# A change to a kernel

A Trainium2 kernel in Tile. Each change is traced through the code before it is run; then its result is given, and at the end why.

## The inputs

The reference program's inputs, by name, type and shape:

~~~text
x: float32 [8, 256, 1024]
ctx_4096: float32 [8, 256, 1024]
L0_attn_w_qkv: float32 [1024, 1536]
L0_attn_w_o: float32 [1024, 1024]
L0_xattn_Wq: float32 [1024, 1024]
L0_xattn_bq: float32 [1024]
L0_xattn_Wk: float32 [1024, 1024]
L0_xattn_bk: float32 [1024]
L0_ffn_qweight: int32 [8, 1024, 32]
L0_ffn_lut4: float32 [1024, 16]
L0_ffn_lut8: float32 [1024, 256]
L0_ffn_bias: float32 [1024]
~~~

## The kernel

This version passes the check below. Parts that the changes do not touch are left out, as marked.

~~~python
from contextlib import ExitStack
import concourse.bass as bass
import concourse.tile as tile
from concourse import mybir
from concourse.bass import ts
from concourse.masks import make_identity
from concourse._compat import with_exitstack
F32 = mybir.dt.float32
BF16 = mybir.dt.bfloat16
I32 = mybir.dt.int32
AF = mybir.ActivationFunctionType
ALU = mybir.AluOpType
AX = mybir.AxisListType
PSUM = bass.MemoryType.PSUM
P = 128
B, S, D = 8, 256, 1024
NT = B * S // P
KC = D // P
NST = S // P
HD = 32
NKV = 8
EPS = 1e-5
EST_T = 64.0
NEG = -3.0e38
ROPE_THETA = 10000.0
def run(steps):
    for _ in steps:
        pass
@with_exitstack
def decoder_layer(
# ... lines 31 to 36 left out
    w_q: bass.AP,
    w_kv: bass.AP,
    w_o: bass.AP,
    wq: bass.AP,
    wk: bass.AP,
    wk_t: bass.AP,
    bq: bass.AP,
    bk: bass.AP,
    qweight: bass.AP,
    lut4: bass.AP,
    lut8: bass.AP,
    f_bias: bass.AP,
    rope: bass.AP,
    bit: bass.AP,
    out: bass.AP,
):
    nc = tc.nc
    const = ctx.enter_context(tc.tile_pool(name="const", bufs=1))
    small = ctx.enter_context(tc.tile_pool(name="small", bufs=4))
    dram = ctx.enter_context(tc.tile_pool(name="dram", bufs=1, space=bass.MemoryType.DRAM))
    p_tp = ctx.enter_context(tc.tile_pool(name="p_tp", bufs=2, space=PSUM))
    def bank(pool, tag, bufs=None):
        return pool.tile([P, 512], F32, tag=tag, name=tag, bufs=bufs)
    ident = const.tile([P, P], F32, name="ident")
    make_identity(nc, ident)
    eps = const.tile([P, 1], F32, name="eps")
    nc.vector.memset(eps, EPS)
    ones = const.tile([P, 1], F32, name="ones")
    nc.vector.memset(ones, 1.0)
    causal = const.tile([P, S], F32, name="causal")
    nc.gpsimd.memset(causal, 0.0)
    nc.gpsimd.affine_select(
        out=causal,
        in_=causal,
        compare_op=ALU.is_ge,
        fill=NEG,
        base=P,
        pattern=[[-1, S]],
        channel_multiplier=1,
    )
# ... lines 77 to 83 stand in the diff
    k_d = [dram.tile([P, 2, S], F32, name=f"k_d{b}") for b in range(B)]
    v_d = [dram.tile([P, NST, NKV * HD], F32, name=f"v_d{b}") for b in range(B)]
    h1_d = [dram.tile([P, D], F32, name=f"h1_d{t}") for t in range(NT)]
    h2_d = [dram.tile([P, D], F32, name=f"h2_d{t}") for t in range(NT)]
    def left_side(eng, a11, a12, a21, a22, s1, s2, s3, s4):
        eng.tensor_tensor(s1, a21, a22, ALU.add)
        eng.tensor_tensor(s2, s1, a11, ALU.subtract)
        eng.tensor_tensor(s3, a11, a21, ALU.subtract)
        eng.tensor_tensor(s4, a12, s2, ALU.subtract)
        return [None, a11, a12, s4, a22, s1, s2, s3]
    def right_side(eng, b11, b12, b21, b22, t1, t2, t3, t4):
        eng.tensor_tensor(t1, b12, b11, ALU.subtract)
        eng.tensor_tensor(t2, b22, t1, ALU.subtract)
# ... lines 97 to 110 stand in the diff
        yield
        zb = bank(pool, "z")
        product(5, zb, True)
        put(1, 1, zb)
        yield
        product(7, xb, False)
        add(1, 1, xb)
        yield
        product(3, zb, False)
        add(0, 1, zb)
        yield
        product(4, xb, False)
        put(1, 0, xb)
        yield
    def token_rows(a, w, n=512):
        def product(i, ps, start):
            for k in range(4):
                nc.tensor.matmul(
                    ps[:, :n],
                    lhsT=a[i][:, k, :],
                    rhs=w[i][:, k, :],
                    start=start and k == 0,
                    stop=k == 3,
                    skip_group_check=not start,
                )
        return product
    def weight_rows(w, t):
        def product(i, ps, start):
            for d in range(4):
                for k in range(4):
                    nc.tensor.matmul(
                        ps[:, ts(d, P)],
                        lhsT=w[i][:, k, ts(d, P)],
                        rhs=t[i][:, k, :],
                        start=start and d == 0 and k == 0,
                        stop=k == 3,
                        skip_group_check=True,
                    )
        return product
    def quads(pool, src, tag, width=512):
        t = [pool.tile([P, 4, width], F32, name=f"{tag}{i}", tag=f"{tag}{i}") for i in range(7)]
# ... lines 152 to 160 stand in the diff
        sums = (s[:, 0], s[:, 1], t[:, 1, low], s[:, 2])
        if side is left_side:
            return side(nc.gpsimd, t[:, 0, low], t[:, 0, high], t[:, 1, low], t[:, 1, high], *sums)
        return side(nc.gpsimd, t[:, 0, low], t[:, 1, low], t[:, 0, high], t[:, 1, high], *sums)
    def transpose_rows(dst, srcs):
        for i, half in ((i, half) for i in range(len(srcs)) for half in range(2)):
            ps = bank(p_tp, "tp")
            for q in range(4):
                nc.tensor.transpose(ps[:, ts(q, P)], srcs[i][:, ts(4 * half + q, P)], ident)
            to = dst[:, i, 4 * half : 4 * half + 4, :].rearrange("p k s -> p (k s)")
            if half:
                nc.vector.tensor_copy(to, ps)
            else:
                nc.scalar.copy(to, ps)
    def layernorm(tiles):
        n = len(tiles)
        mv = small.tile([P, n, 2], F32, tag="mv", name="mv")
        for i, t in enumerate(tiles):
            st = small.tile([P, 2, 6], F32, tag="st", name="st")
            for half in range(2):
                nc.vector.bn_stats(st[:, half, :], t[:, ts(half, 512)])
            nc.vector.bn_aggr(mv[:, i, :], st.rearrange("p a b -> p (a b)"))
        sd = small.tile([P, n], F32, tag="sd", name="sd")
        nc.scalar.activation(sd, mv[:, :, 1], AF.Sqrt, bias=eps)
        rs = small.tile([P, n], F32, tag="rs", name="rs")
        nc.vector.reciprocal(rs, sd)
        for i, t in enumerate(tiles):
# ... lines 188 to 296 stand in the diff
        n = HD * 4 * jn
        pairs = acc[:, :n].rearrange("p (r j i two) -> p r j i two", r=4, j=jn, two=2)
        order = "p (j r i two) -> p r j i two" if jn == 4 else "p (r j i two) -> p r j i two"
        ra = f_pool.tile([P, 512], F32, tag="ra", name="ra")
        rb = f_pool.tile([P, 512], F32, tag="rb", name="rb")
        pa, pb = (t[:, :n].rearrange(order, r=4, j=jn, two=2) for t in (ra, rb))
        cos, nsin, sin = (
            cs[:, st : st + 1, None, ts(i, 16)].to_broadcast([P, 4, jn, 16]) for i in range(3)
        )
        nc.vector.tensor_tensor(pa[..., 0], pairs[..., 0], cos, ALU.mult)
        nc.vector.tensor_tensor(pa[..., 1], pairs[..., 1], cos, ALU.mult)
# ... lines 308 to 320 stand in the diff
        q_t = [f_pool.tile([P, 4, S], F32, tag=f"q_t{jb}", name="q_t", bufs=1) for jb in range(2)]
        acc = {}
        def put_q(st, half, ps):
            acc[st, half] = f_pool.tile([P, 512], F32, tag="acc", name="acc", bufs=4)
            nc.scalar.copy(acc[st, half], ps)
            if (st, half) == (1, 0):
                finish_q(st, half)
        def add_q(st, half, ps):
            nc.vector.tensor_tensor(acc[st, half], ps, acc[st, half], ALU.add)
            finish_q(st, half)
        def finish_q(st, half):
            rotate(acc[st, half], st, 4, q_t[half][:, :, ts(st, P)])
        def put_kv(st, half, ps):
            n = NKV * HD
            if half:
                nc.scalar.copy(v[:, st, :], ps[:, :n])
                return
            acc[st] = f_pool.tile([P, 512], F32, tag="acc", name="acc", bufs=4)
            nc.scalar.copy(acc[st][:, :n], ps[:, :n])
            if st == 1:
                rotate(acc[st], st, 2, k_t[:, :, ts(st, P)])
        def add_kv(st, half, ps):
            n = NKV * HD
            to = v[:, st, :] if half else acc[st][:, :n]
            nc.vector.tensor_tensor(to, ps[:, :n], to, ALU.add)
# ... lines 346 to 469 stand in the diff
            to = tiles[st][:, ts(half, 512)]
            nc.vector.tensor_tensor(to, ps, to, ALU.add)
        yield from winograd(p2, token_rows(a, w2), add, add)
        layernorm(tiles)
# ... lines 474 to 510 stand in the diff
            bias = wkq[:, 4 * dh : 4 * dh + 4, None].to_broadcast([P, 4, P])
            nc.vector.tensor_tensor(to, ps.rearrange("p (d s) -> p d s", d=4), bias, ALU.add)
# ... lines 513 to 519 stand in the diff
        scale = 1.0 / D**0.5
        q2 = q2s.pop(b)
        softs[b] = []
        for st in range(NST):
            ps = bank(p3, "sc", 1)
            for d in range(KC):
                nc.tensor.matmul(
                    ps[:, :S],
                    lhsT=q2[:, d, ts(st, P)],
                    rhs=ct_b[:, d, :],
                    start=(d == 0),
                    stop=(d == KC - 1),
                )
            uh = c_pool.tile([P, D], BF16, tag="junk", name="uh")
            own = small.tile([P, 1], F32, tag="own", name="own")
            nc.vector.tensor_tensor_reduce(
                uh, h[b][st], u_bc, 1.0, bqk, op0=ALU.mult, op1=ALU.add, accum_out=own
            )
            nm = small.tile([P, 1], F32, tag="nm2", name="nm2")
            nc.vector.tensor_reduce(nm, ps[:, :S], AX.X, ALU.max)
            nc.vector.tensor_tensor(nm, nm, own, ALU.add)
            nc.vector.tensor_tensor(nm, own, nm, ALU.subtract)
            nc.vector.tensor_scalar(nm, nm, scale, None, ALU.mult)
            pr = c_pool.tile([P, S], F32, tag="pr2", name="pr2", bufs=2)
            sm = small.tile([P, 1], F32, tag="sm2", name="sm2")
            nc.scalar.activation(pr, ps[:, :S], AF.Exp, bias=nm, scale=scale, accum_out=sm)
            rsum = small.tile([P, 1], F32, tag="rs2", name="rs2")
            nc.vector.reciprocal(rsum, sm)
            softs[b].append((pr, rsum))
    def values(b):
        c_b = c_pool.tile([P, NST, D], F32, tag="c_b", name="c_b")
        nc.sync.dma_start(c_b, c[b].rearrange("(c p) d -> p c d", p=P))
        tiles = h[b]
        for st, (pr, rsum) in enumerate(softs.pop(b)):
            tp = bank(p_tp, "tp")
            for q in range(NST):
                nc.tensor.transpose(tp[:, ts(q, P)], pr[:, ts(q, P)], ident)
# ... lines 557 to 563 stand in the diff
                        lhsT=pt[:, ts(q, P)],
                        rhs=c_b[:, q, ts(half, 512)],
                        start=(q == 0),
                        stop=(q == NST - 1),
                    )
                to = tiles[st][:, ts(half, 512)]
                nc.vector.scalar_tensor_tensor(to, ps, rsum, to, op0=ALU.mult, op1=ALU.add)
        layernorm(tiles)
        for st in range(NST):
            nc.sync.dma_start(h2_d[NST * b + st], tiles[st])
    def feed_forward(b):
        tiles = h.pop(b)
        h_t = c_pool.tile([P, NST, KC, P], F32, tag="h_t2", name="h_t2")
        transpose_rows(h_t, tiles)
        a = token_sides(left_side, c_pool, "sf", h_t)
        for st, t in enumerate(tiles):
            sq = c_pool.tile([P, D], BF16, tag="junk", name="sq")
            i = NST * b + st
            nc.scalar.activation(sq, t, AF.Square, accum_out=norms[:, i : i + 1])
            nc.gpsimd.tensor_tensor(t, t, bias_bc, ALU.add)
# ... lines 584 to 594 stand in the diff
        for n, _ in enumerate(q_project(i) if i < B else range(4)):
# ... lines 596 to 602 stand in the diff
            run(feed_forward(i - 1))
    s3_stack.close()
    late = ctx.enter_context(tc.tile_pool(name="late", bufs=1))
    p4 = ctx.enter_context(tc.tile_pool(name="p4", bufs=2, space=PSUM))
    high = late.tile([P, NT], I32, name="high")
    nc.vector.tensor_scalar(high, norms, EST_T * EST_T, None, ALU.is_gt)
    most = late.tile([P, 1], F32, name="most")
    nc.vector.tensor_reduce(most, high, AX.X, ALU.max)
    ps = bank(p4, "mm")
    nc.tensor.matmul(ps[:1, :1], lhsT=most, rhs=ones, start=True, stop=True)
    count = late.tile([1, 1], I32, name="count")
    nc.vector.tensor_copy(count, ps[:1, :1])
    found = nc.values_load(count[:1, :1], min_val=0, max_val=P)
    with tc.If(found > 0):
        with tc.tile_pool(name="d", bufs=1, side="right") as d_pool:
            bits_h = d_pool.tile([P, 32], I32, name="bits_h")
            nc.sync.dma_start(bits_h, bit)
# ... lines 620 to 632 stand in the diff
                h_t = d_pool.tile([P, 1, KC, P], F32, tag="h_t", name="h_t")
                transpose_rows(h_t, [hh])
                nc.vector.tensor_tensor(hh, hh, bias_h, ALU.add)
                for half in range(2):
                    ps = bank(p4, "mm")
                    for k in range(KC):
                        nc.tensor.matmul(
                            ps,
                            lhsT=h_t[:, 0, k, :],
                            rhs=wh[k][:, ts(half, 512)],
                            start=(k == 0),
                            stop=(k == KC - 1),
                        )
                    to = hh[:, ts(half, 512)]
                    nc.vector.tensor_tensor(to, ps, to, ALU.add)
                layernorm([hh])
                y = d_pool.tile([P, D], F32, tag="y", name="y")
                nc.sync.dma_start(y, out[ts(t, P), :])
                nc.vector.copy_predicated(y, high[:, t : t + 1].to_broadcast([P, D]), hh)
                nc.sync.dma_start(out[ts(t, P), :], y)
def _rope_table(np):
    inv_freq = (1.0 / ROPE_THETA ** (np.arange(0, HD, 2, dtype=np.float32) / np.float32(HD))).astype(
        np.float32
    )
    angles = np.arange(S, dtype=np.float32)[:, None] * inv_freq[None, :]
    cos, sin = np.cos(angles), np.sin(angles)
    return np.concatenate([cos, -sin, sin], axis=1).astype(np.float32)
def kernel(**inputs):
    import numpy as np
    import concourse.bacc as bacc
    from concourse.bass_utils import run_bass_kernel_spmd
    given = {k: np.asarray(v) for k, v in inputs.items()}
    x, c = given["x"], given["ctx_4096"]
    bit = np.left_shift(np.uint32(1), np.arange(32, dtype=np.uint32)).view(np.int32)
    w_qkv = given["L0_attn_w_qkv"]
    w_o = given["L0_attn_w_o"].reshape(2, 4, 4, HD, D).transpose(0, 2, 1, 3, 4).reshape(D, D)
    wk = given["L0_xattn_Wk"]
    wk_bk = np.concatenate([wk, given["L0_xattn_bk"][:, None], np.zeros((D, 1), np.float32)], axis=1)
    def blocks(w):
        return w.reshape(2, 4, P, 2, -1).transpose(0, 3, 2, 1, 4)
    def pieces(w, n, width):
        return w.reshape(KC, P, n, width).transpose(2, 1, 0, 3)
    arrays = {
# ... lines 676 to 692 left out
        "bit": np.tile(bit, (P, 1)),
# ... lines 694 to 705 left out
~~~

## The check

Each version is built for the chip and then run in the instruction-level simulator with its race detector on. The run must end, and the outputs must be finite and agree with the reference within bounds. A version can fail by a data race, a semaphore race, a deadlock, NaN or inf, wrong values, a read of memory that it has not written, or a refusal by the build. The simulator fills memory that was never written with NaN and refuses most reads of bytes that still belong to an earlier tile. Tile gives a tile its slot at its first write; tiles of one tag take their slots in the order in which the code first writes them, while other ready work may be reordered; a deadlock over slots is found when the kernel is built.

## Change 1, to the kernel above

~~~diff
--- before.py
+++ after.py
@@ -77,7 +77,8 @@
     bqk = const.tile([P, 1], F32, name="bqk")
     wkq = const.tile([P, KC], F32, name="wkq")
     norms = const.tile([P, NT], F32, name="norms")
-    m_d = dram.tile([2, 2, P, 4, 512], F32, name="m_d")
+    m_d = dram.tile([KC, P, D + 2], F32, name="m_d")
+    wr_d = dram.tile([KC, P, D], F32, name="wr_d")
     wf_d = dram.tile([2, 2, P, 4, 512], F32, name="wf_d")
     u_d = dram.tile([D], F32, name="u_d")
     q_d = [dram.tile([2, P, 4, S], F32, name=f"q_d{b}") for b in range(B)]
@@ -97,14 +98,14 @@
         eng.tensor_tensor(t3, b22, b12, ALU.subtract)
         eng.tensor_tensor(t4, b21, t2, ALU.subtract)
         return [None, b11, b21, b22, t4, t1, t2, t3]
-    def winograd(pool, product, put, add):
-        xb = bank(pool, "x")
+    def winograd(pool, product, put, add, xbufs=None):
+        xb = bank(pool, "x", xbufs)
         product(1, xb, True)
         put(0, 0, xb)
         yield
-        yb = bank(pool, "y")
-        product(2, yb, True)
-        add(0, 0, yb)
+        zb = bank(pool, "z")
+        product(2, zb, True)
+        add(0, 0, zb)
         yield
         product(6, xb, False)
         put(0, 1, xb)
@@ -152,9 +153,9 @@
         for i in (0, 2, 1, 3):
             nc.sync.dma_start(t[i], src[i // 2, i % 2])
         return t
-    def right_quads(pool, src, tag, width=512):
+    def right_quads(eng, pool, src, tag, width=512):
         b11, b12, b21, b22, t1, t2, t4 = quads(pool, src, tag, width)
-        return right_side(nc.gpsimd, b11, b12, b21, b22, t1, t2, b12, t4)
+        return right_side(eng, b11, b12, b21, b22, t1, t2, b12, t4)
     def token_sides(side, pool, tag, t):
         s = pool.tile([P, 3, 4, P], F32, tag=tag, name=tag, bufs=1)
         low, high = slice(0, 4), slice(4, 8)
@@ -188,109 +189,119 @@
             nc.vector.tensor_scalar(
                 t, t, mv[:, i, 0:1], rs[:, i : i + 1], op0=ALU.subtract, op1=ALU.mult
             )
-    def dequant(pool, bits, planes, lut, width, put):
+    def dequant(pool, bits, planes, lut, width, bufs):
         leaves = 1 << (planes - 1)
         words = width // 32
         for oi in range(KC):
-            qw = pool.tile([P, planes, D // 32], I32, tag="qw", name="qw")
+            qw = pool.tile([P, planes, D // 32], I32, tag="qw", name="qw", bufs=bufs)
             nc.sync.dma_start(qw, qweight[:planes, ts(oi, P), :].rearrange("b o w -> o b w"))
-            lt = pool.tile([P, leaves, 2], F32, tag="lt", name="lt")
+            lt = pool.tile([P, leaves, 2], F32, tag="lt", name="lt", bufs=bufs)
             nc.sync.dma_start(lt, lut[ts(oi, P), :].rearrange("o (k two) -> o k two", two=2))
-            for i0 in range(0, D, 512):
-                row = pool.tile([P, 512], F32, tag="row", name="row")
-                for i in range(i0, i0 + 512, width):
-                    m = pool.tile([P, planes, words, 32], I32, tag="m", name="m", bufs=1)
-                    nc.vector.tensor_tensor(
-                        m,
-                        qw[:, :, i // 32 : i // 32 + words, None].to_broadcast([P, planes, words, 32]),
-                        bits[:, None, None, :].to_broadcast([P, planes, words, 32]),
-                        ALU.bitwise_and,
+            for i in range(0, D, width):
+                m = pool.tile([P, planes, words, 32], I32, tag="m", name="m")
+                nc.vector.tensor_tensor(
+                    m,
+                    qw[:, :, i // 32 : i // 32 + words, None].to_broadcast([P, planes, words, 32]),
+                    bits[:, None, None, :].to_broadcast([P, planes, words, 32]),
+                    ALU.bitwise_and,
+                )
+                m3 = m.rearrange("p b w s -> p b (w s)")
+                t = pool.tile([P, leaves, width], F32, tag="t", name="t", bufs=bufs)
+                nc.scalar.copy(t, lt[:, :, 0:1].to_broadcast([P, leaves, width]))
+                nc.vector.copy_predicated(
+                    t,
+                    m3[:, 0:1, :].to_broadcast([P, leaves, width]),
+                    lt[:, :, 1:2].to_broadcast([P, leaves, width]),
+                )
+                for lev in range(1, planes):
+                    step = 1 << lev
+                    n = leaves // step
+                    nc.vector.copy_predicated(
+                        t[:, 0::step, :],
+                        m3[:, lev : lev + 1, :].to_broadcast([P, n, width]),
+                        t[:, step // 2 :: step, :],
                     )
-                    m3 = m.rearrange("p b w s -> p b (w s)")
-                    t = pool.tile([P, leaves, width], F32, tag="t", name="t", bufs=1)
-                    nc.any.tensor_copy(t, lt[:, :, 0:1].to_broadcast([P, leaves, width]))
-                    nc.vector.copy_predicated(
-                        t,
-                        m3[:, 0:1, :].to_broadcast([P, leaves, width]),
-                        lt[:, :, 1:2].to_broadcast([P, leaves, width]),
-                    )
-                    for lev in range(1, planes):
-                        step = 1 << lev
-                        n = leaves // step
-                        nc.vector.copy_predicated(
-                            t[:, 0::step, :],
-                            m3[:, lev : lev + 1, :].to_broadcast([P, n, width]),
-                            t[:, step // 2 :: step, :],
-                        )
-                    nc.any.tensor_copy(row[:, i - i0 : i - i0 + width], t[:, 0, :])
-                    yield
-                put(oi, row, i0)
+                nc.sync.dma_start(wr_d[oi, :, i : i + width], t[:, 0, :])
                 yield
-    s1_stack = ExitStack()
-    dq = s1_stack.enter_context(tc.tile_pool(name="dq", bufs=1))
-    bits = dq.tile([P, 32], I32, name="bits")
-    def keep_low(oi, row, i0):
-        tp = bank(p_tp, "tp")
-        for q in range(4):
-            nc.tensor.transpose(tp[:, ts(q, P)], row[:, ts(q, P)], ident)
-        stage = dq.tile([P, 4, P], F32, tag="stage", name="stage")
-        nc.scalar.copy(stage.rearrange("p q o -> p (q o)"), tp)
-        nc.gpsimd.dma_start(wf_d[i0 // 512, oi // 4, :, :, ts(oi % 4, P)], stage)
-    low = dequant(dq, bits, 4, lut4, 64, keep_low)
-    def low_steps(n):
-        for _ in range(n):
-            next(low, None)
-    p1 = s1_stack.enter_context(tc.tile_pool(name="p1", bufs=1, space=PSUM))
+    def transpose_weights(pool, oi, put):
+        row = pool.tile([P, D], F32, tag="row", name="row")
+        nc.sync.dma_start(row, wr_d[oi])
+        for half in range(2):
+            tp = bank(p_tp, "tp")
+            for q in range(4):
+                nc.tensor.transpose(tp[:, ts(q, P)], row[:, ts(4 * half + q, P)], ident)
+            put(tp, half)
+    m_stack = ExitStack()
+    m_pool = m_stack.enter_context(tc.tile_pool(name="m", bufs=1))
     third = (D + 2) // 3
-    with tc.tile_pool(name="m", bufs=2, side="right") as m_pool:
-        wq_0 = m_pool.tile([P, KC, P], F32, tag="wq", name="wq")
-        nc.sync.dma_start(wq_0, wq[0])
-        wks = []
+    def weight_product():
+        bq_bc = m_pool.tile([P, D], F32, name="bq_bc")
+        nc.sync.dma_start(bq_bc, bq.partition_broadcast(P))
+        wide = m_pool.tile([P, D], F32, tag="wide", name="wide")
+        nc.sync.dma_start(wide, bk.partition_broadcast(P))
+        nc.vector.tensor_tensor_reduce(
+            wide, wide, bq_bc, 1.0, 0.0, op0=ALU.mult, op1=ALU.add, accum_out=bqk
+        )
         for n in range(3):
-            t = m_pool.tile([P, KC, third], F32, tag=f"wk{n}", name="wk", bufs=1)
-            nc.sync.dma_start(t, wk[n])
-            wks.append(t)
-        nc.sync.dma_start(bits, bit)
-        bq_bc = m_pool.tile([P, D], F32, name="bq_bc", bufs=1)
-        nc.sync.dma_start(bq_bc, bq.partition_broadcast(P))
-        bk_bc = m_pool.tile([P, D], F32, tag="wide", name="bk_bc")
-        nc.sync.dma_start(bk_bc, bk.partition_broadcast(P))
-        nc.vector.tensor_tensor_reduce(
-            bk_bc, bk_bc, bq_bc, 1.0, 0.0, op0=ALU.mult, op1=ALU.add, accum_out=bqk
-        )
-        w_pool = s1_stack.enter_context(tc.tile_pool(name="wa", bufs=1))
-        for i in range(KC):
-            wq_i = wq_0
-            if i:
-                wq_i = m_pool.tile([P, KC, P], F32, tag="wq", name="wq")
+            wk_n = m_pool.tile([P, KC, third], F32, tag="wk", name="wk", bufs=2)
+            nc.sync.dma_start(wk_n, wk[n])
+            for i in range(KC):
+                wq_i = m_pool.tile([P, KC, P], F32, tag="wq", name="wq", bufs=2)
                 nc.sync.dma_start(wq_i, wq[i])
-            m = m_pool.tile([P, D + 2], F32, tag="m", name="m")
-            for n in range(3):
-                ps = bank(p1, "mm", 2)[:, :third]
+                yield
+                ps = bank(p2, "z")[:, :third]
                 for k in range(KC):
                     nc.tensor.matmul(
                         ps,
                         lhsT=wq_i[:, k, :],
-                        rhs=wks[n][:, k, :],
+                        rhs=wk_n[:, k, :],
                         start=(k == 0),
                         stop=(k == KC - 1),
                     )
-                nc.scalar.copy(m[:, ts(n, third)], ps)
-                low_steps(2)
-            nc.sync.dma_start(
-                m_d[i // 4, :, :, i % 4, :].rearrange("n p c -> p n c"),
-                m[:, :D].rearrange("p (n c) -> p n c", n=2),
-            )
-            nc.sync.dma_start(u_d[ts(i, P)].rearrange("(p o) -> p o", o=1), m[:, D : D + 1])
-            wide = m_pool.tile([P, D], F32, tag="wide", name="wide")
-            nc.sync.dma_start(wide, wk_t[ts(i, P), :])
-            nc.vector.tensor_tensor_reduce(
-                wide, wide, bq_bc, 1.0, 0.0, op0=ALU.mult, op1=ALU.add, accum_out=wkq[:, i : i + 1]
-            )
-            if i == 0:
-                w1q = right_quads(w_pool, w_q, "wq")
-                w1kv = right_quads(w_pool, w_kv, "wkv", NKV * HD)
+                m = m_pool.tile([P, third], F32, tag="m", name="m", bufs=2)
+                nc.scalar.copy(m, ps)
+                nc.sync.dma_start(m_d[i, :, ts(n, third)], m)
+                if n == 2:
+                    u = D - 2 * third
+                    nc.sync.dma_start(u_d[ts(i, P)].rearrange("(p o) -> p o", o=1), m[:, u : u + 1])
+                    wide = m_pool.tile([P, D], F32, tag="wide", name="wide")
+                    nc.sync.dma_start(wide, wk_t[ts(i, P), :])
+                    nc.vector.tensor_tensor_reduce(
+                        wide, wide, bq_bc, 1.0, 0.0, op0=ALU.mult, op1=ALU.add,
+                        accum_out=wkq[:, i : i + 1],
+                    )
+    dq = m_stack.enter_context(tc.tile_pool(name="dq", bufs=1))
+    bits = dq.tile([P, 32], I32, name="bits")
+    low = dequant(dq, bits, 4, lut4, 128, 2)
+    def low_steps(n):
+        for _ in range(n):
+            next(low, None)
+    def low_transposes(oi):
+        def put(tp, half):
+            stage = dq.tile([P, 4, P], F32, tag="stage", name="stage")
+            nc.scalar.copy(stage.rearrange("p q o -> p (q o)"), tp)
+            nc.sync.dma_start(wf_d[half, oi // 4, :, :, ts(oi % 4, P)], stage)
+        transpose_weights(dq, oi, put)
+    s1_stack = ExitStack()
+    p1 = s1_stack.enter_context(tc.tile_pool(name="p1", bufs=2, space=PSUM))
+    w_pool = s1_stack.enter_context(tc.tile_pool(name="wa", bufs=1, side="right"))
     f_pool = s1_stack.enter_context(tc.tile_pool(name="f", bufs=2, side="right"))
+    def tokens_of(b):
+        xt = f_pool.tile([P, NST, KC, P], F32, tag="xt", name="xt")
+        for st, half in ((0, 0), (0, 1), (1, 1), (1, 0)):
+            low_high = slice(4 * half, 4 * half + 4)
+            nc.sync.dma_start(xt[:, st, low_high], x_t[b, :, st, low_high])
+            if b == 0 and st == 0:
+                nc.sync.dma_start(raw_q[2 * half], w_q[half, 0])
+        return xt
+    raw_q = [w_pool.tile([P, 4, 512], F32, name=f"wq{i}") for i in range(7)]
+    xt_0 = tokens_of(0)
+    nc.sync.dma_start(raw_q[1], w_q[0, 1])
+    nc.sync.dma_start(raw_q[3], w_q[1, 1])
+    b11, b12, b21, b22, t1, t2, t4 = raw_q
+    w1q = right_side(nc.vector, b11, b12, b21, b22, t1, t2, b12, t4)
+    w1kv = right_quads(nc.vector, w_pool, w_kv, "wkv", NKV * HD)
+    nc.sync.dma_start(bits, bit)
     cs = f_pool.tile([P, NST, 48], F32, name="cs", bufs=1)
     nc.sync.dma_start(cs, rope.rearrange("(s p) a -> p s a", p=P))
     def rotate(acc, st, jn, to):
@@ -308,13 +319,16 @@
         nc.vector.tensor_tensor(pb[..., 0], pairs[..., 1], nsin, ALU.mult)
         nc.vector.tensor_tensor(pb[..., 1], pairs[..., 0], sin, ALU.mult)
         nc.gpsimd.tensor_tensor(ra[:, :n], ra[:, :n], rb[:, :n], ALU.add)
-        tp = bank(p_tp, "tp")
-        for j in range(jn):
-            nc.tensor.transpose(tp[:, ts(j, P)], ra[:, ts(j, P)], ident)
-        nc.scalar.copy(to, tp[:, :n].rearrange("p (j s) -> p j s", j=jn))
+        def turn():
+            tp = bank(p_tp, "tp")
+            for j in range(jn):
+                nc.tensor.transpose(tp[:, ts(j, P)], ra[:, ts(j, P)], ident)
+            tp = tp[:, :n].rearrange("p (j s) -> p j s", j=jn)
+            nc.scalar.mul(to, tp, 1.0 / HD**0.5 if jn == 4 else 1.0)
+        later.append(turn)
+    later = []
     def front(b):
-        xt = f_pool.tile([P, NST, KC, P], F32, tag="xt", name="xt")
-        nc.sync.dma_start(xt, x_t[b])
+        xt = tokens_of(b) if b else xt_0
         a = token_sides(left_side, f_pool, "sx", xt)
         k_t = f_pool.tile([P, 2, S], F32, tag="k_t", name="k_t", bufs=1)
         v = f_pool.tile([P, NST, NKV * HD], F32, tag="v", name="v", bufs=1)
@@ -346,124 +360,129 @@
             if not half:
                 rotate(acc[st], st, 2, k_t[:, :, ts(st, P)])
         yield from winograd(p1, token_rows(a, w1q), put_q, add_q)
-        for jb in range(2):
-            nc.sync.dma_start(q_d[b][jb], q_t[jb])
+        def keep_q():
+            for jb in range(2):
+                nc.sync.dma_start(q_d[b][jb], q_t[jb])
+        later.append(keep_q)
         yield from winograd(p1, token_rows(a, w1kv, NKV * HD), put_kv, add_kv)
-        nc.sync.dma_start(k_d[b], k_t)
-        nc.sync.dma_start(v_d[b], v)
+        def keep_kv():
+            nc.sync.dma_start(k_d[b], k_t)
+            nc.sync.dma_start(v_d[b], v)
+        later.append(keep_kv)
+    n = 0
+    due = []
     for b in range(B):
         for _ in front(b):
-            low_steps(1)
-    run(low)
+            for f in due:
+                f()
+            due, later[:] = later[:], []
+            n += 1
+            if n % 3 == 0:
+                low_steps(1)
+    for f in due + later:
+        f()
     s1_stack.close()
-    w_pool = ctx.enter_context(tc.tile_pool(name="w", bufs=1))
-    m_pool = ctx.enter_context(tc.tile_pool(name="mq", bufs=1))
+    w_pool = ctx.enter_context(tc.tile_pool(name="w", bufs=1, side="right"))
+    o_stack = ExitStack()
+    p2 = o_stack.enter_context(tc.tile_pool(name="p2", bufs=1, space=PSUM))
+    o_pool = o_stack.enter_context(tc.tile_pool(name="o", bufs=2, side="right"))
     a_stack = ExitStack()
-    p2 = a_stack.enter_context(tc.tile_pool(name="p2", bufs=1, space=PSUM))
     a_pool = a_stack.enter_context(tc.tile_pool(name="a", bufs=2, side="right"))
-    h_pool = a_stack.enter_context(tc.tile_pool(name="ha", bufs=4, side="right"))
-    k_diags = []
-    for i in range(2):
-        kd = a_pool.tile([P, 2, 4, S], F32, tag=f"kd{i}", name="kd", bufs=1)
-        nc.gpsimd.memset(kd, 0.0)
-        k_diags.append(kd)
+    fetched = {}
     def fetch_qkv(b):
-        q_t = [a_pool.tile([P, 4, S], F32, tag="q_t", name="q_t", bufs=3) for _ in range(2)]
+        k_t = a_pool.tile([P, 2, S], F32, tag="k_t", name="k_t")
+        nc.sync.dma_start(k_t, k_d[b])
+        q_t = []
+        for jb in range(2):
+            t = a_pool.tile([P, 4, S], F32, tag="q_t", name="q_t", bufs=3)
+            nc.sync.dma_start(t, q_d[b][jb])
+            q_t.append(t)
         v = a_pool.tile([P, NST, NKV * HD], F32, tag="v", name="v")
-        k_diag = k_diags[b % 2]
-        nc.sync.dma_start(q_t[0], q_d[b][0])
-        for r in range(4):
-            rows = slice(HD * r, HD * r + HD)
-            nc.sync.dma_start(k_diag[rows, :, r, :], k_d[b][rows])
         nc.sync.dma_start(v, v_d[b])
-        nc.sync.dma_start(q_t[1], q_d[b][1])
-        return q_t, k_diag, v
-    fetched = {0: fetch_qkv(0)}
-    w2 = right_quads(w_pool, w_o, "w")
-    def softmax_block(q_t, k_diag, jb, j, st, r0, nr, pt):
-        scale = 1.0 / HD**0.5
-        nk = P * (st + 1)
-        ps = bank(p2, "sc", 2)
-        nc.tensor.matmul(
-            ps,
-            lhsT=q_t[jb][:, j, ts(st, P)],
-            rhs=k_diag[:, jb, r0 : r0 + nr, :nk],
-            start=True,
-            stop=True,
-        )
-        pr = a_pool.tile([P, 512], F32, tag="pr", name="pr", bufs=4)
-        pr3 = pr.rearrange("p (h t) -> p h t", h=nr)
-        nc.vector.tensor_tensor(
-            pr3,
-            ps.rearrange("p (h t) -> p h t", h=nr),
-            causal[:, None, S - nk :].to_broadcast([P, nr, nk]),
-            ALU.add,
-        )
-        nm = small.tile([P, nr], F32, tag="nm", name="nm")
-        nc.vector.tensor_reduce(nm, pr3, AX.X, ALU.max)
-        nc.vector.tensor_scalar(nm, nm, -scale, None, ALU.mult)
-        sums = small.tile([P, nr], F32, tag="sums", name="sums")
-        for i in range(nr):
-            nc.scalar.activation(
-                pr3[:, i, :],
-                pr3[:, i, :],
-                AF.Exp,
-                bias=nm[:, i : i + 1],
-                scale=scale,
-                accum_out=sums[:, i : i + 1],
-            )
-        rsum = small.tile([P, nr], F32, tag="rsum", name="rsum")
-        nc.vector.reciprocal(rsum, sums)
-        nc.gpsimd.tensor_tensor(
-            pr3, pr3, rsum[:, :, None].to_broadcast([P, nr, nk]), ALU.mult
-        )
-        tp = bank(p_tp, "tp")
-        for q in range(4):
-            nc.tensor.transpose(tp[:, ts(q, P)], pr[:, ts(q, P)], ident)
-        to = pt[:, : st + 1, r0 : r0 + nr, :]
-        src = tp.rearrange("p (r k s) -> p k r s", r=nr, k=st + 1)
-        if st:
-            nc.scalar.copy(to, src)
-        else:
-            nc.vector.tensor_copy(to, src)
+        fetched[b] = q_t, k_t, v
+    fetch_qkv(0)
+    w2 = right_quads(nc.gpsimd, w_pool, w_o, "w")
     o_ts = {}
-    def attend(b, between):
-        q_t, k_diag, v = fetched.pop(b)
-        if b + 1 < B:
-            fetched[b + 1] = fetch_qkv(b + 1)
-        o_t = a_pool.tile([P, NST, KC, P], F32, tag="o_t", name="o_t")
-        o_ts[b] = o_t
-        for jb in range(2):
-            for st in range(NST):
-                pv = bank(p2, "pv", 1)
-                for j0 in range(0, 4, 2):
-                    pts = []
-                    for j in range(j0, j0 + 2):
-                        pt = a_pool.tile([P, NST, 4, P], F32, tag="pt", name="pt", bufs=4)
-                        for r0, nr in ((0, 2), (2, 2)) if st else ((0, 4),):
-                            softmax_block(q_t, k_diag, jb, j, st, r0, nr, pt)
-                        pts.append(pt)
-                    for j, pt in zip(range(j0, j0 + 2), pts):
-                        for kt in range(st + 1):
-                            for r in range(4):
-                                nc.tensor.matmul(
-                                    pv[HD * r : HD * r + HD, ts(j, P)],
-                                    lhsT=v[:, kt, ts(4 * jb + r, HD)],
-                                    rhs=pt[:, kt, r, :],
-                                    start=(kt == 0),
-                                    stop=(kt == st),
-                                    tile_position=(0, HD * r),
-                                )
-                    next(between, None)
-                nc.scalar.copy(
-                    o_t[:, st, 4 * jb : 4 * jb + 4, :].rearrange("p k s -> p (k s)"), pv
+    class Visit:
+        def __init__(self, b, jb, st, j0, nj):
+            self.b, self.jb, self.st, self.j0, self.nj = b, jb, st, j0, nj
+            self.nk = P * (st + 1)
+        def scores(self):
+            q_t, k_t, self.v = fetched[self.b]
+            self.ps = [p2.tile([P, 2, 512], F32, tag=f"sc{i}", name="sc") for i in range(2)]
+            for j in range(self.nj):
+                for r in range(4):
+                    rows = slice(HD * r, HD * r + HD)
+                    nc.tensor.matmul(
+                        self.ps[r // 2][:, r % 2, j * self.nk : (j + 1) * self.nk],
+                        lhsT=q_t[self.jb][rows, self.j0 + j, ts(self.st, P)],
+                        rhs=k_t[rows, self.jb, : self.nk],
+                        start=True,
+                        stop=True,
+                    )
+        def softmax(self):
+            n, nk = 2 * self.nj, self.nk
+            self.pr = []
+            for half in range(2):
+                pr = a_pool.tile([P, n, nk], F32, tag="pr", name="pr", bufs=4)
+                nc.vector.tensor_tensor(
+                    pr,
+                    self.ps[half].rearrange("p r (j t) -> p (r j) t", t=nk),
+                    causal[:, None, S - nk :].to_broadcast([P, n, nk]),
+                    ALU.add,
                 )
-        run(between)
+                nm = small.tile([P, n], F32, tag="nm", name="nm")
+                nc.vector.tensor_reduce(nm, pr, AX.X, ALU.max, negate=True)
+                sums = small.tile([P, n], F32, tag="sums", name="sums")
+                for i in range(n):
+                    nc.scalar.activation(
+                        pr[:, i, :],
+                        pr[:, i, :],
+                        AF.Exp,
+                        bias=nm[:, i : i + 1],
+                        accum_out=sums[:, i : i + 1],
+                    )
+                rsum = small.tile([P, n], F32, tag="rsum", name="rsum")
+                nc.vector.reciprocal(rsum, sums)
+                nc.gpsimd.tensor_tensor(
+                    pr, pr, rsum[:, :, None].to_broadcast([P, n, nk]), ALU.mult
+                )
+                self.pr.append(pr)
+        def turn(self, half):
+            st, nj = self.st, self.nj
+            if half == 0:
+                self.pt = a_pool.tile([P, st + 1, 4, nj, P], F32, tag="pt", name="pt")
+            blocks = self.pr[half].rearrange("p n (k s) -> p (n k) s", s=P)
+            for i in range(2):
+                tp = bank(p_tp, "tp")
+                for q in range(4):
+                    nc.tensor.transpose(tp[:, ts(q, P)], blocks[:, 4 * i + q, :], ident)
+                to = self.pt[:, :, 2 * half + i, :, :]
+                src = tp.rearrange("p (j k s) -> p k j s", j=nj, k=st + 1)
+                if st:
+                    nc.scalar.copy(to, src)
+                else:
+                    nc.vector.tensor_copy(to, src)
+        def values(self):
+            b, st, nj = self.b, self.st, self.nj
+            pv = bank(p_tp, "tp")[:, : nj * P]
+            for kt in range(st + 1):
+                for r in range(4):
+                    nc.tensor.matmul(
+                        pv[HD * r : HD * r + HD, :],
+                        lhsT=self.v[:, kt, ts(4 * self.jb + r, HD)],
+                        rhs=self.pt[:, kt, r, :, :],
+                        start=(kt == 0),
+                        stop=(kt == st),
+                        tile_position=(0, HD * r),
+                    )
+            j = 4 * self.jb + self.j0
+            nc.scalar.copy(o_ts[b][:, st, j : j + nj, :].rearrange("p k s -> p (k s)"), pv)
     def project(b):
-        a = token_sides(left_side, a_pool, "so", o_ts.pop(b))
+        a = token_sides(left_side, o_pool, "so", o_ts.pop(b))
         tiles = []
         for st in range(NST):
-            t = h_pool.tile([P, D], F32, tag="h", name="h")
+            t = o_pool.tile([P, D], F32, tag="h", name="h", bufs=4)
             nc.sync.dma_start(t, x[ts(NST * b + st, P), :])
             tiles.append(t)
         def add(st, half, ps):
@@ -474,37 +493,104 @@
         for st in range(NST):
             nc.sync.dma_start(h1_d[NST * b + st], tiles[st])
         yield
-    for b in range(B):
-        attend(b, project(b - 1) if b else iter(()))
-    run(project(B - 1))
-    a11, a12, a21, a22 = (m_pool.tile([P, 4, 512], F32, name=f"m{i}") for i in range(4))
-    for t, src in ((a11, m_d[0, 0]), (a12, m_d[1, 0]), (a21, m_d[0, 1]), (a22, m_d[1, 1])):
-        nc.sync.dma_start(t, src)
+    product = weight_product()
+    def products(n):
+        for _ in range(n):
+            next(product, None)
+            yield
+    def weights_turned(n):
+        for _ in range(n):
+            low_transposes(turned[0])
+            turned[0] += 1
+            yield
+    turned = [0]
+    mw = []
+    def cross_weights():
+        m_stack.close()
+        pool = ctx.enter_context(tc.tile_pool(name="mq", bufs=1))
+        quad = {}
+        for kh, dh in ((0, 0), (0, 1), (1, 1), (1, 0)):
+            quad[dh, kh] = t = pool.tile([P, 4, 512], F32, name=f"m{dh}{kh}")
+            nc.sync.dma_start(
+                t, m_d[4 * kh : 4 * kh + 4, :, ts(dh, 512)].rearrange("k p c -> p k c")
+            )
+        sums = [pool.tile([P, 4, 512], F32, name=f"ms{i}") for i in range(3)]
+        a21 = quad[1, 0]
+        mw.extend(
+            left_side(
+                nc.gpsimd, quad[0, 0], quad[0, 1], a21, quad[1, 1], sums[0], sums[1], a21, sums[2]
+            )
+        )
+    ROUNDS = [(jb, *r) for jb in range(2) for r in ((0, 0, 4), (1, 0, 2), (1, 2, 2))]
+    visits = [Visit(b, *r) for b in range(B) for r in ROUNDS]
+    EACH = len(ROUNDS)
+    LAG = 2
+    todo = iter(())
+    left, portions = 0, 1
+    def fill():
+        nonlocal left, portions
+        n = -(-left // portions)
+        for _ in range(n):
+            next(todo, None)
+        left, portions = left - n, portions - 1
+    def chain(*its):
+        for it in its:
+            yield from it
+    todo, left, portions = products(12), 12, 2 * (EACH + LAG)
+    for k in range(len(visits) + LAG):
+        b = k // EACH
+        if k < len(visits):
+            if k % EACH == 0:
+                o_ts[b] = o_pool.tile([P, NST, KC, P], F32, tag="o_t", name="o_t")
+            visits[k].scores()
+        if k >= LAG:
+            visits[k - LAG].values()
+        if k >= EACH and k % EACH == LAG:
+            run(todo)
+            parts, left = [project(b - 1)], 8
+            if b <= 4:
+                parts.append(products(3))
+                left += 3
+            if 3 <= b <= 5:
+                parts.append(weights_turned(3 if b < 5 else 2))
+                left += 3 if b < 5 else 2
+            todo, portions = chain(*parts), 2 * EACH
+            if b == 3:
+                run(low)
+            if b == 6:
+                cross_weights()
+        if k < len(visits):
+            visits[k].softmax()
+            if k % EACH == 1 and b + 1 < B:
+                fetch_qkv(b + 1)
+        fill()
+        if k % 2 == 0:
+            low_steps(3)
+        if 1 <= k <= len(visits):
+            visits[k - 1].turn(0)
+        fill()
+        if 1 <= k <= len(visits):
+            visits[k - 1].turn(1)
+    run(todo)
     a_stack.close()
     s3_stack = ExitStack()
-    p3 = s3_stack.enter_context(tc.tile_pool(name="p3", bufs=1, space=PSUM))
-    ms_pool = s3_stack.enter_context(tc.tile_pool(name="ms", bufs=1, side="right"))
-    c_pool = s3_stack.enter_context(tc.tile_pool(name="c", bufs=1, side="right"))
-    ms = [ms_pool.tile([P, 4, 512], F32, name=f"ms{i}") for i in range(3)]
-    mw = left_side(nc.vector, a11, a12, a21, a22, ms[0], ms[1], a21, ms[2])
-    u_bc = c_pool.tile([P, D], F32, name="u_bc")
+    c1_pool = s3_stack.enter_context(tc.tile_pool(name="c1", bufs=1))
+    u_bc = c1_pool.tile([P, D], F32, name="u_bc")
     nc.sync.dma_start(u_bc, u_d.partition_broadcast(P))
-    bias_bc = c_pool.tile([P, D], F32, name="bias_bc")
-    nc.sync.dma_start(bias_bc, f_bias.partition_broadcast(P))
     h = {}
     q2s = {}
     softs = {}
     def fetch_h(b):
         h[b] = []
         for st in range(NST):
-            t = c_pool.tile([P, D], F32, tag="h", name="h", bufs=6)
+            t = c1_pool.tile([P, D], F32, tag="h", name="h", bufs=6)
             nc.sync.dma_start(t, h1_d[NST * b + st])
             h[b].append(t)
     def q_project(b):
-        h_t = c_pool.tile([P, NST, KC, P], F32, tag="h_t", name="h_t")
+        h_t = c1_pool.tile([P, NST, KC, P], F32, tag="h_t", name="h_t")
         transpose_rows(h_t, h[b])
-        t = token_sides(right_side, c_pool, "th", h_t)
-        q2 = c_pool.tile([P, KC, S], F32, tag="q2", name="q2")
+        t = token_sides(right_side, c1_pool, "th", h_t)
+        q2 = c1_pool.tile([P, KC, S], F32, tag="q2", name="q2")
         q2s[b] = q2
         def put(dh, st, ps):
             to = q2[:, 4 * dh : 4 * dh + 4, ts(st, P)]
@@ -513,7 +599,7 @@
         def add(dh, st, ps):
             to = q2[:, 4 * dh : 4 * dh + 4, ts(st, P)]
             nc.vector.tensor_tensor(to, ps.rearrange("p (d s) -> p d s", d=4), to, ALU.add)
-        return winograd(p3, weight_rows(mw, t), put, add)
+        return winograd(p3, weight_rows(mw, t), put, add, 2)
     def score(b):
         ct_b = c_pool.tile([P, KC, S], F32, tag="ct_b", name="ct_b")
         nc.sync.dma_start(ct_b, c_t[b])
@@ -557,7 +643,7 @@
             pt = c_pool.tile([P, S], F32, tag="pt2", name="pt2", bufs=2)
             nc.scalar.copy(pt, tp[:, :S])
             for half in range(2):
-                ps = bank(p3, "pv", 1)
+                ps = bank(p3, "pv", 2)
                 for q in range(NST):
                     nc.tensor.matmul(
                         ps,
@@ -584,11 +670,17 @@
         def add(st, half, ps):
             to = tiles[st][:, ts(half, 512)]
             nc.vector.tensor_tensor(to, ps, to, ALU.add)
-        yield from winograd(p3, token_rows(a, wf), add, add)
+        yield from winograd(p3, token_rows(a, wf), add, add, 2)
         layernorm(tiles)
         for st in range(NST):
             nc.sync.dma_start(out[ts(NST * b + st, P), :], tiles[st])
     fetch_h(0)
+    run(project(B - 1))
+    o_stack.close()
+    p3 = s3_stack.enter_context(tc.tile_pool(name="p3", bufs=1, space=PSUM))
+    c_pool = s3_stack.enter_context(tc.tile_pool(name="c", bufs=1, side="right"))
+    bias_bc = c_pool.tile([P, D], F32, name="bias_bc")
+    nc.sync.dma_start(bias_bc, f_bias.partition_broadcast(P))
     for i in range(B + 1):
         if i + 1 < B:
             fetch_h(i + 1)
@@ -596,7 +688,7 @@
             if n == 3 and i > 0:
                 values(i - 1)
         if i == 0:
-            wf = right_quads(w_pool, wf_d, "w")
+            wf = right_quads(nc.gpsimd, w_pool, wf_d, "w")
         if i < B:
             score(i)
         if i > 0:
@@ -620,13 +712,12 @@
             bias_h = d_pool.tile([P, D], F32, name="bias_h")
             nc.sync.dma_start(bias_h, f_bias.partition_broadcast(P))
             wh = [d_pool.tile([P, D], F32, name=f"wh{k}") for k in range(KC)]
-            def keep_high(oi, row, i0):
-                tp = bank(p_tp, "tp")
+            def put(tp, half):
                 for q in range(4):
-                    nc.tensor.transpose(tp[:, ts(q, P)], row[:, ts(q, P)], ident)
-                for q in range(4):
-                    nc.scalar.copy(wh[i0 // P + q][:, ts(oi, P)], tp[:, ts(q, P)])
-            run(dequant(d_pool, bits_h, 8, lut8, 64, keep_high))
+                    nc.scalar.copy(wh[4 * half + q][:, ts(oi, P)], tp[:, ts(q, P)])
+            run(dequant(d_pool, bits_h, 8, lut8, 64, 1))
+            for oi in range(KC):
+                transpose_weights(d_pool, oi, put)
             for t in range(NT):
                 hh = d_pool.tile([P, D], F32, tag="hh", name="hh")
                 nc.sync.dma_start(hh, h2_d[t])
~~~

### Trace

1. The hunks in order.
 - `m_d` becomes [KC, P, D+2], and a new DRAM tile `wr_d` appears.
 - `winograd` drops tag `y`, uses `z` twice and takes `xbufs`.
 - `right_quads` takes an engine.
 - `dequant` now stores its rows to `wr_d`, and `transpose_weights` reads them back.
 - The Wq·Wk product becomes the generator `weight_product`, which writes `m_d`, `u_d` and `wkq` and uses PSUM tag `z` of `p2`.
 - Stage one has new pools, `raw_q`, `tokens_of`, and deferred `later` closures.
 - Attention becomes `Visit` with PSUM tags `sc0`/`sc1`. The drive loop adds `fill`, `products`, `weights_turned` and `cross_weights`.
 - Stage three gets `c1_pool`, and `p3` and `c_pool` open later. `x` and `pv` get 2 buffers.
 - The rare branch uses `transpose_weights`.

2. PSUM banks. `p_tp` holds 2 throughout.
 - Stage one: `x` 2 + `z` 2 gives 6 with `p_tp`.
 - Stage two: `sc0` and `sc1` are [P, 2, 512] F32, 4 KiB or 2 banks each, so 4, plus `x` 1 and `z` 1, plus 2 = 8.
 - Stage three: `sc` 1, `x` 2, `z` 1, `pv` 2, plus 2 = 8. `p3` opens after `o_stack.close()` frees `p2`.
 All fit the 8 banks.

3. Does `z` at one buffer in `p2` deadlock? The first `zb` takes product 2 and is read by `add(0, 0, zb)`. The second `zb` is first written by product 5, after that last reader in code. Products 5 and 3 then share it. `weight_product` also takes `z`, but `chain` runs `project` to its end before `products`, so no `z` tile is requested while another is still to be used. This closes.

4. SBUF in stage two, in bytes per partition.
 - `m`: 4096 + 4096 + 2·10944 + 2·4096 + 2·1368 = 41008.
 - `dq`: 128 + 1024 + 128 + 2048 + 8192 + 2048 + 4096 = 17664.
 - `w`: 7·8192 = 57344.
 - `o`: 6144 + 16384 + 16384 = 38912.
 - `a`: 4096 + 12288 + 4096 + 16384 + 16384 = 53248.
 The sum is 208176. `const` adds about 1.7 KB and `small` about 1.5 KB, near 211440. The Trainium skill's SBUF page gives about 208 KiB usable, 212992. It fits by about 1.5 KB. After `cross_weights`, `mq` needs 57344 against 58672 freed. `c1` needs 51200 against the 53248 of `a`. Stage three ends near 210112. Stage one is about 84 KiB + 51 KiB + 57 KiB, which is smaller.

5. Row tiles in `scores`. Each r takes partitions 32r to 32r+31, a different row tile, and writes `self.ps[r // 2][:, r % 2, ...]`. The four values of r land in four different banks. The Trainium skill's PSUM page says different row tiles must not write one bank at once; here they do not. For st = 0, nj·nk = 4·128 = 512; for st = 1, 2·256 = 512. Each bank is filled before `softmax` reads it. The groups with `start=True` in one bank are on disjoint columns and each is a single matmul, so clearing bits harms no sum.

6. Layout. `"p r (j t) -> p (r j) t"` gives pr index r·nj + j. `blocks[:, 4 * i + q, :]` walks j and then k for r = 2·half + i, and `"p (j k s) -> p k j s"` matches `pt[:, :, 2 * half + i]`. `values` reads `pt[:, kt, r]`, [P, nj, P], into nj·P columns. The softmax scale moved into `turn` of `rotate` (1/√HD when jn is 4, the q side), which matches the removed `scale`. This closes.

7. `q_t` has three slots. `fetch_qkv(b + 1)` at k % 6 = 1 writes two tiles; the second waits for `q_t[0]` of b. Its last reader is `scores` at k % 6 = 2, which needs only loaded tiles and `sc` banks freed by `softmax`. There is no cycle.

8. Low weights. `run(low)` at b = 3 finishes `dequant`, so `wr_d` is full before `weights_turned`, which runs 3 + 3 + 2 = 8 times for b = 3, 4, 5. `run(todo)` at the b = 6 visit drains these before `m_stack.close()`. `wf_d` is complete.

9. Is `weight_product` equally complete? Its loops are 3 values of n by 8 values of i, and each trip is: load `wq_i`, `yield`, matmul, `nc.scalar.copy(m, ps)`, store to `m_d`. The yield stands before the matmul. The first `next` does the prelude and stops at yield 1 with no matmul done; the j-th `next` finishes trip j−1 and stops at yield j. All 24 trips therefore need 25 calls.

10. Count of the calls. `products(12)` makes 12. `fill` with left = 12 and portions = 16 takes ceil(12/16) = 1 each time until left is 0, and `run(todo)` adds none beyond 12. The branch `k >= EACH and k % EACH == LAG`, with EACH = 6 and k from 0 to 49, fires at k = 8, 14, 20, 26, 32, 38, 44, so b = 1 to 7. `if b <= 4: parts.append(products(3))` holds for b = 1, 2, 3, 4, adding 12. The total is 24.

11. Does another line advance `product`? `low` gets `run(low)`, but `product` is named only in `next(product, None)` inside `products`. (The inner `product` names in `winograd`, `token_rows` and `weight_rows` are other functions.) The left-out lines lie inside functions and the later part not touched by the diff; none can name this new generator. So it stays suspended at yield 24: n = 2, i = 7, before the matmul.

12. What is therefore never written: `m_d[7, :, 684:1026]`, `u_d[896:1024]` and `wkq[:, 7]`, since the stores of the trip n = 2, i = 7 never get issued.

13. Who reads them? At b = 6, `cross_weights` loads `m_d[4 * kh : 4 * kh + 4, :, ts(dh, 512)]`; with kh = 1, dh = 1 it covers k = 7, columns 512 to 1023, of which 684 to 1023 are unwritten. That holds NaN. `left_side` on gpsimd takes `quad[1, 1]` as a22, for `s1 = a21 + a22`, then s2 and s4. Later `u_bc` loads `u_d` with its last 128 entries unwritten, and `bias = wkq[:, 4 * dh : ...]` reads column 7 at dh = 1.

14. Does the build stop it first? Each of the three tiles is written in part before it is read, so a per-tile view finds earlier writers. None was an earlier tile's bytes as the code shows: each is the only tile of its tag, and the `dram` and `const` pools open at the start. The unwritten bytes are thus plain NaN fill.

15. Remaining places. `fetch_h(0)` before `run(project(B - 1))` reads `h1_d[0:2]`, stored by `project(0)`. `keep_q` and `keep_kv` run one step after the turns they follow in `due`. `p3` and `c_pool` are bound before `q_project` is called. No other fault shows.

16. Forecast: the build goes through and stages one and two run. The missing 25th call of `weight_product` is certain on every schedule. Its first effect is an unwritten DRAM read, at the load of `quad[1, 1]`. NaN on the way is the likeliest report; a report as an unwritten read is the alternative.

Verdict before the run: it produces NaN or inf (chance of passing: 4 in 100).

### Result

The version produced NaN or inf.

~~~text
NonfiniteError: m_d_83 has 43520 nan elements, 16.6015625%
~~~

## Trying a fix

Steps 9 to 13 found this fault: the 43520 NaN elements of `m_d_83` are 128 × 340, columns 684 to 1023 of k = 7, or 16.6 percent of one [128, 4, 512] load. The repair must supply the 25th call before `cross_weights`; the opening portion has room.

~~~diff
--- before.py
+++ after.py
@@ -537,5 +537,5 @@
         for it in its:
             yield from it
-    todo, left, portions = products(12), 12, 2 * (EACH + LAG)
+    todo, left, portions = products(13), 13, 2 * (EACH + LAG)
     for k in range(len(visits) + LAG):
         b = k // EACH
~~~

Thirteen opening calls plus 4 · 3 make 25, so the last trip stores its parts of `m_d` and `u_d` and fills `wkq[:, 7]` before `cross_weights`. The 16 opening portions hold 13 calls, and no pool grows. Tag `z` is still taken within one step. Wrong values in stage three, hidden until now by the NaN, remain the main risk; its printed layouts agree. Chance of passing: 85 in 100.

The patched version passed the check.

The pass confirms that the 25th call was the missing piece and that no second failure lay behind it in this check; the patched version was not run on a chip. The patch cures the fault: the last trip now issues its stores. It adds one call to the opening portions, and the later calls each finish one trip further on. By the code, `run(product)` before `cross_weights()` would do as well; that form was not run.

## Why change 1 failed

A generator with one `yield` in each trip, before the work, finishes a trip only on the following `next`, so N trips need N + 1 calls. The rule comes from the code, and the NaN fill from the check. Before the change, the product was a plain loop that ran to its end, so no count of calls could cut it short. A chip run (not run) would be harmed: stale DRAM and SBUF bytes would enter the weights and biases.

The trace in hindsight. Steps 9 and 10 decided it, and step 13 names the very load in the message.

Step 8 is false in "`run(low)` at b = 3 finishes `dequant`". Stage one has 8 × 14 = 112 yields, so 37 calls. Even k from 0 to 18 add 10 × 3 = 30. That is 67 before k = 20, while 64 yields need 65, so `low` was already exhausted. Its conclusion that `wr_d` is full by then stands.

Step 11 rested partly on left-out lines; the message bears out that none advances `product`. The patched version's pass settles the space and slot doubts of steps 3, 4 and 7 for the check.

To carry over. When a block becomes a generator advanced by a fixed number of `next` calls, note whether the `yield` stands before or after the work: with one `yield` in each trip, before the work, N trips need N + 1 calls, so add up every call made before the first reader.
